# A change to a kernel

A Trainium2 kernel in Tile for eight cores. Each change is traced through the code before it is run; then its result is given, and at the end why.

## The inputs

From the reference program:

~~~python
kernel_name = 'mk_xattn_ffn_d1_seqx_r4_37f202'
~~~

The reference program's inputs, by name, type and shape, before any split over the cores:

~~~text
x: bfloat16 [8, 112, 256]
ctx_1024: bfloat16 [8, 375, 256]
L0_ffn_gate_w: bfloat16 [256, 8]
L0_ffn_w1: bfloat16 [8, 256, 1024]
L0_ffn_b1: bfloat16 [8, 1024]
L0_ffn_w2: bfloat16 [8, 1024, 256]
L0_ffn_b2: bfloat16 [8, 256]
~~~

## The kernel

This version passes the check below.

~~~python
from concourse import mybir
from concourse.replica_groups import CoreAddress, get_dma_mask_from_physical, logical_to_physical_core_id
F32 = mybir.dt.float32
F16 = mybir.dt.float16
BF = mybir.dt.bfloat16
U32 = mybir.dt.uint32
I32 = mybir.dt.int32
ACTF = mybir.ActivationFunctionType
OP = mybir.AluOpType
AX = mybir.AxisListType
T, D, V, E, FF = 112, 256, 375, 8, 1024
NB, JB = 3, 16
CAP = NB * JB
NB2 = 4
MW = 2 * NB * JB + 2
VP, VJ = 125, 3
G = E + 1
EPS = 1e-5
NARM = 512
ALL8 = ("core_a", "core_b", "hbm")
def input_shard_spec():
    return {
        "x": (ALL8, None, None),
        "ctx_1024": (ALL8, None, None),
        "L0_ffn_w1": (ALL8, None, None),
        "L0_ffn_b1": (ALL8, None),
        "L0_ffn_w2": (ALL8, None, None),
        "L0_ffn_b2": (ALL8, None),
    }
def peer_masks(chip, node):
    phys = [logical_to_physical_core_id(8 * chip + r, node) for r in range(8)]
    return [get_dma_mask_from_physical(phys[r], phys[0]) for r in range(1, 8)]
def kernel(tc, ins, outs):
    nc = tc.nc
    x_in, ctx_in = ins["x"], ins["ctx_1024"]
    gw_in = ins["L0_ffn_gate_w"]
    w1_in, b1_in, w2_in, b2_in = (ins["L0_ffn_" + n] for n in ("w1", "b1", "w2", "b2"))
    out = outs[0]
    pe, dve, act, pool = nc.tensor, nc.vector, nc.scalar, nc.gpsimd
    with (
        tc.sbuf_pool(name="sb", bufs=1) as sb,
        tc.psum_pool(name="psH", bufs=3) as psH,
        tc.psum_pool(name="psY", bufs=3) as psY,
        tc.psum_pool(name="psC", bufs=1) as psC,
    ):
        recv = sb.tile([128, E, MW], BF, name="recv")
        recv_t = recv[:, :, :2 * CAP].rearrange("p r (k i j) -> p r k i j", k=2, i=NB)
        recv2 = sb.tile([128, E, 2, NB2, JB], BF, name="recv2")
        yr2 = sb.tile([128, NB2, D], BF, name="yrb")
        every2 = sb.tile([T, E, D], BF, name="every2")
        yr = [sb.tile([128, D], BF, name=f"yr{i}") for i in range(NB)]
        near = sb.tile([T, 3, D], BF, name="near")
        far = sb.tile([T, 4, D], BF, name="far")
        shared = [recv[:], *[t[:] for t in yr], near[:], far[:], recv2[:], yr2[:], every2[:]]
        def dummies(n, ps=psY, cols=512):
            d_ps = ps.tile([128, 512], F32, name="d_ps", tag="y" if ps is psY else "h")
            for _ in range(n):
                pe.matmul(d_ps[:, :cols], lhsT=zeros[:, :128], rhs=zeros[:, :cols], start=True, stop=True)
        with (
            tc.collective(replica_groups=[list(range(8))], shared_outs=shared, sems=NB + 6) as cc,
            tc.manual_schedule(),
        ):
            x_sb = sb.tile([T, D], BF, name="x_sb")
            nc.sync.dma_start(out=x_sb[:], in_=x_in[0])
            ctx = sb.tile([VP, VJ, D], BF, name="ctx")
            nc.scalar.dma_start(out=ctx[:], in_=ctx_in[0].rearrange("(p j) d -> p j d", j=VJ))
            gw = sb.tile([128, 2, E], BF, name="gw")
            nc.sync.dma_start(out=gw[:], in_=gw_in[:, :].rearrange("(k p) e -> p k e", p=128))
            b1r = sb.tile([8, 128], BF, name="b1r")
            nc.sync.dma_start(out=b1r[:], in_=b1_in[0].rearrange("(c p) -> c p", p=128))
            b2r = sb.tile([1, D], BF, name="b2r")
            nc.sync.dma_start(out=b2r[:], in_=b2_in[:, :])
            w1 = sb.tile([128, 2, FF], BF, name="w1")
            nc.sync.dma_start(out=w1[:], in_=w1_in[0].rearrange("(k p) f -> p k f", p=128))
            w2 = sb.tile([128, 8, D], BF, name="w2")
            nc.sync.dma_start(out=w2[:], in_=w2_in[0].rearrange("(c p) d -> p c d", p=128))
            act.preload_act_table_set("natural_log_exp_and_others")
            zeros = sb.tile([128, 512], BF, name="zeros")
            dve.memset(zeros[:], 0.0)
            avg = sb.tile([128, 128], BF, name="avg")
            dve.memset(avg[:], 1.0 / D)
            ident = sb.tile([128, 128], BF, name="ident")
            pool.memset(ident[:], 1.0)
            pool.affine_select(out=ident[:], in_=ident[:], compare_op=OP.is_equal, fill=0.0,
                               base=0, pattern=[[-1, 128]], channel_multiplier=1)
            identh = sb.tile([128, 128], F16, name="identh")
            dve.tensor_copy(out=identh[:], in_=ident[:])
            mhalf = sb.tile([T, 1], F32, name="mhalf")
            dve.memset(mhalf[:], -0.5)
            ones_h = sb.tile([1, 128], F16, name="ones_h")
            dve.memset(ones_h[:], 1.0)
            ones_t = sb.tile([T, 128], F16, name="ones_t")
            dve.memset(ones_t[:], 1.0)
            ones_b = sb.tile([1, 128], BF, name="ones_b")
            dve.memset(ones_b[:], 1.0)
            gg = sb.tile([128, 2, 2, G], F16, name="gg")
            dve.memset(gg[:, :, 0, E:G], 1.0 / D)
            dve.memset(gg[:, :, 1, E:G], 0.0)
            utri = sb.tile([T, T], F16, name="utri")
            pool.memset(utri[:], 1.0)
            pool.affine_select(out=utri[:], in_=utri[:], compare_op=OP.is_ge, fill=0.0,
                               base=0, pattern=[[1, T]], channel_multiplier=-1)
            iota_e = sb.tile([T, E], U32, name="iota_e")
            pool.iota(iota_e[:], pattern=[[1, E]], base=0, channel_multiplier=0)
            base_e = sb.tile([1, E], F16, name="base_e")
            pool.iota(base_e[:], pattern=[[128, E]], base=0, channel_multiplier=0,
                      allow_small_or_imprecise_dtypes=True)
            dummies(6)
            st1 = sb.tile([T, 6], F32, name="st1")
            dve.bn_stats(out=st1[:], in_=x_sb[:])
            mv1 = sb.tile([T, 2], F32, name="mv1")
            dve.bn_aggr(out=mv1[:], in_=st1[:])
            xch = sb.tile([T, D], F16, name="xch")
            dve.tensor_scalar(out=xch[:], in0=x_sb[:], scalar1=mv1[:, 0:1], scalar2=None, op0=OP.subtract)
            xcl = sb.tile([T, D], F16, name="xcl")
            dve.scalar_tensor_tensor(out=xcl[:], in0=x_sb[:], scalar=mv1[:, 0:1], in1=xch[:],
                                     op0=OP.subtract, op1=OP.subtract)
            nmx1 = sb.tile([T, 1], F32, name="nmx1")
            rs1 = sb.tile([T, 1], F32, name="rs1")
            pool.tensor_scalar(out=rs1[:], in0=mv1[:, 1:2], scalar1=EPS, scalar2=None, op0=OP.add)
            pool.tensor_tensor(out=rs1[:], in0=rs1[:], in1=mhalf[:], op=OP.pow)
            nrs1 = sb.tile([T, 1], F32, name="nrs1")
            pool.tensor_scalar(out=nrs1[:], in0=rs1[:], scalar1=-1.0, scalar2=None, op0=OP.mult)
            pool.tensor_scalar(out=nmx1[:], in0=mv1[:, 0:1], scalar1=-1.0, scalar2=None, op0=OP.mult)
            iota_s = sb.tile([T, NB, E, JB], F16, name="iota_s")
            pool.iota(iota_s[:], pattern=[[JB, NB], [128, E], [1, JB]], base=1, channel_multiplier=0,
                      allow_small_or_imprecise_dtypes=True)
            ctxT = sb.tile([128, 2, VJ, VP], BF, name="ctxT")
            cps = [psH.tile([128, VJ, 128], BF, name="c_ps", tag="h") for _ in range(2)]
            xh_ps = psC.tile([128, 2, T], F16, name="xh_ps", tag="c0")
            for k in range(2):
                for j in range(VJ):
                    pe.transpose(cps[k][:, j, :VP], ctx[:, j, k * 128:(k + 1) * 128], ident[:VP, :VP])
                if k == 0:
                    for kk in range(2):
                        pe.transpose(xh_ps[:, kk, :], xch[:, kk * 128:(kk + 1) * 128], identh[:T, :T])
            gm_ps = psY.tile([128, E], F32, name="gm_ps", tag="y")
            for k in range(2):
                pe.matmul(gm_ps[:], lhsT=avg[:], rhs=gw[:, k, :], start=(k == 0), stop=(k == 1))
            xl_ps = psC.tile([128, 2, T], F16, name="xl_ps", tag="c1")
            for k in range(2):
                pe.transpose(xl_ps[:, k, :], xcl[:, k * 128:(k + 1) * 128], identh[:T, :T])
            dve.tensor_copy(out=ctxT[:, 0, :, :], in_=cps[0][:, :, :VP])
            act.copy(out=ctxT[:, 1, :, :], in_=cps[1][:, :, :VP])
            xhT = sb.tile([128, 2, T], F16, name="xhT")
            dve.tensor_copy(out=xhT[:], in_=xh_ps[:])
            xlT = sb.tile([128, 2, T], F16, name="xlT")
            act.copy(out=xlT[:], in_=xl_ps[:])
            s_ps = psH.tile([T, VJ, VP], F32, name="s_ps", tag="h")
            for n, (lhs, k) in enumerate(((xhT, 0), (xhT, 1), (xlT, 0), (xlT, 1))):
                pe.matmul(s_ps[:], lhsT=lhs[:, k, :], rhs=ctxT[:, k, :, :], start=(n == 0), stop=(n == 3))
            gc = sb.tile([128, 2, E], F32, name="gc")
            dve.tensor_tensor(out=gc[:], in0=gw[:], in1=gm_ps[:, None, :].broadcast_to([128, 2, E]), op=OP.subtract)
            dve.tensor_copy(out=gg[:, :, 0, :E], in_=gc[:])
            dve.tensor_tensor(out=gg[:, :, 1, :E], in0=gc[:], in1=gg[:, :, 0, :E], op=OP.subtract)
            cg_ps = psY.tile([VP, VJ, 2, G], F32, name="cg_ps", tag="y")
            for j in range(VJ):
                for k in range(2):
                    pe.matmul(cg_ps[:, j, :, :], lhsT=ctxT[:, k, j, :], rhs=gg[:, k, :, :], start=(k == 0), stop=(k == 1))
            xg_ps = psY.tile([T, 2, G], F32, name="xg_ps", tag="y")
            for k in range(2):
                pe.matmul(xg_ps[:], lhsT=xhT[:, k, :], rhs=gg[:, k, :, :], start=(k == 0), stop=False)
            for k in range(2):
                pe.matmul(xg_ps[:, 0, :], lhsT=xlT[:, k, :], rhs=gg[:, k, 0, :], start=False, stop=(k == 1))
            dummies(3, psH)
            nmx = sb.tile([T, 1], F32, name="nmx")
            junk = sb.tile([T, VJ, VP], BF, name="junk")
            dve.tensor_scalar(out=junk[:], in0=s_ps[:], scalar1=nrs1[:], scalar2=3.0e38,
                              op0=OP.mult, op1=OP.min, accum_out=nmx[:])
            prob = sb.tile([T, VJ, VP], F16, name="prob")
            ssum = sb.tile([T, 1], F32, name="ssum")
            act.activation(out=prob[:], in_=s_ps[:], func=ACTF.Exp, bias=nmx[:], scale=rs1[:], accum_out=ssum[:])
            cg = sb.tile([VP, VJ, G], F32, name="cg")
            dve.tensor_reduce(out=cg[:], in_=cg_ps[:].rearrange("p j h g -> p j g h"), op=OP.add, axis=AX.X)
            cgh = sb.tile([VP, VJ, G], F16, name="cgh")
            dve.tensor_copy(out=cgh[:], in_=cg[:])
            cgl = sb.tile([VP, VJ, G], F16, name="cgl")
            dve.tensor_tensor(out=cgl[:], in0=cg[:], in1=cgh[:], op=OP.subtract)
            xl = sb.tile([T, G], F32, name="xl")
            dve.tensor_reduce(out=xl[:], in_=xg_ps[:].rearrange("p h g -> p g h"), op=OP.add, axis=AX.X)
            pT_ps = psC.tile([VP, VJ, T], F16, name="pT_ps", tag="c0")
            for j in range(VJ):
                pe.transpose(pT_ps[:, j, :], prob[:, j, :], identh[:T, :T])
            rsum = sb.tile([T, 1], F32, name="rsum")
            dve.reciprocal(out=rsum[:], in_=ssum[:])
            dgh = sb.tile([T, T], F16, name="dgh")
            dve.tensor_scalar(out=dgh[:], in0=identh[:T, :T], scalar1=ssum[:], scalar2=None, op0=OP.mult)
            pT = sb.tile([VP, VJ, T], F16, name="pT")
            dve.tensor_copy(out=pT[:], in_=pT_ps[:])
            lp_ps = psC.tile([T, G], F32, name="lp_ps", tag="c1")
            for n, (g, j) in enumerate([(g, j) for g in (cgh, cgl) for j in range(VJ)]):
                pe.matmul(lp_ps[:], lhsT=pT[:, j, :], rhs=g[:, j, :], start=(n == 0), stop=(n == 5))
            u_ps = psY.tile([T, D], F32, name="u_ps", tag="y")
            pe.matmul(u_ps[:], lhsT=dgh[:], rhs=x_sb[:], start=True, stop=False)
            for j in range(VJ):
                pe.matmul(u_ps[:], lhsT=pT[:, j, :], rhs=ctx[:, j, :], start=False, stop=(j == VJ - 1))
            lg = sb.tile([T, G], F32, name="lg")
            dve.scalar_tensor_tensor(out=lg[:], in0=lp_ps[:], scalar=rsum[:], in1=xl[:], op0=OP.mult, op1=OP.add)
            mx8 = sb.tile([T, 8], F32, name="mx8")
            dve.max(out=mx8[:], in_=lg[:, :E])
            d2 = sb.tile([T, 1], F32, name="d2")
            dve.tensor_scalar(out=d2[:], in0=lg[:, E:G], scalar1=lg[:, E:G], scalar2=-1.0, op0=OP.mult, op1=OP.mult)
            ix8 = sb.tile([T, 8], U32, name="ix8")
            dve.max_index(out=ix8[:], in_max=mx8[:], in_values=lg[:, :E])
            nd2 = sb.tile([T, 1], F32, name="nd2")
            dve.tensor_scalar(out=nd2[:], in0=d2[:], scalar1=EPS, scalar2=None, op0=OP.add)
            oneh = sb.tile([T, E], F16, name="oneh")
            dve.tensor_tensor(out=oneh[:], in0=iota_e[:], in1=ix8[:, 0:1].broadcast_to([T, E]), op=OP.is_equal)
            m2 = sb.tile([T, 1], F32, name="m2")
            dve.tensor_tensor(out=m2[:], in0=lg[:, E:G], in1=mv1[:, 0:1], op=OP.add)
            pos_ps = psC.tile([T, E], F32, name="pos_ps", tag="c0")
            pe.matmul(pos_ps[:], lhsT=ones_h[:, :T], rhs=base_e[:], start=True, stop=False)
            pe.matmul(pos_ps[:], lhsT=utri[:], rhs=oneh[:], start=False, stop=True)
            cnt_ps = psC.tile([128, E], F32, name="cnt_ps", tag="c1")
            pe.matmul(cnt_ps[:], lhsT=ones_t[:], rhs=oneh[:], start=True, stop=True)
            sq = sb.tile([T, D], F32, name="sq")
            vs2 = sb.tile([T, 1], F32, name="vs2")
            act.activation(out=sq[:], in_=u_ps[:], func=ACTF.Square, bias=nmx1[:], scale=rsum[:], accum_out=vs2[:])
            lnv = sb.tile([T, 1], F32, name="lnv")
            act.activation(out=lnv[:], in_=vs2[:], func=ACTF.Ln, bias=nd2[:], scale=1.0 / D)
            rs2 = sb.tile([T, 1], F32, name="rs2")
            act.activation(out=rs2[:], in_=lnv[:], func=ACTF.Exp, scale=-0.5)
            x2 = sb.tile([T, D], F32, name="x2")
            act.activation(out=x2[:], in_=u_ps[:], func=ACTF.Copy, scale=rsum[:])
            junk8 = sb.tile([T, E], F32, name="junk8")
            slot = sb.tile([T, 1], F32, name="slot")
            dve.tensor_tensor_reduce(out=junk8[:], in0=pos_ps[:], in1=oneh[:], scale=1.0, scalar=0.0,
                                     op0=OP.mult, op1=OP.add, accum_out=slot[:])
            xc2 = sb.tile([T, D], F16, name="xc2")
            dve.tensor_scalar(out=xc2[:], in0=u_ps[:], scalar1=rsum[:], scalar2=m2[:], op0=OP.mult, op1=OP.subtract)
            P = sb.tile([T, NB, E, JB], F16, name="P")
            dve.tensor_scalar(out=P[:], in0=iota_s[:], scalar1=slot[:], scalar2=rs2[:], op0=OP.is_equal, op1=OP.mult)
            msg = sb.tile([128, E, MW], BF, name="msg")
            msg_t = msg[:, :, :2 * CAP].rearrange("p r (k i j) -> p r k i j", k=2, i=NB)
            cnt8 = sb.tile([128, E], F32, name="cnt8")
            dve.max(out=cnt8[:], in_=cnt_ps[:])
            dve.tensor_copy(out=msg[:, :, 2 * CAP:], in_=cnt8[:, None, 0:1].broadcast_to([128, E, 2]))
            dummies(3, psH)
            for k in range(2):
                g_ps = psH.tile([128, NB, E, JB], F32, name="g_ps", tag="h")
                pe.matmul(g_ps[:], lhsT=xc2[:, k * 128:(k + 1) * 128], rhs=P[:], start=True, stop=True)
                dst = msg_t[:, :, k, :, :].rearrange("p e i j -> p i e j")
                if k == 0:
                    dve.tensor_copy(out=dst, in_=g_ps[:])
                else:
                    act.copy(out=dst, in_=g_ps[:])
            cc.remote_dma_broadcast_einops(recv[:], msg[:], remote_sem=cc.sems[0], rearrange="R p S f -> S p R f")
            cc.wait_inc(cc.sems[0], 16, acquire=[recv[:]])
            nb = sb.tile([T, 1], F32, name="nb")
            dve.tensor_scalar(out=nb[:], in0=mx8[:, 0:1], scalar1=rs2[:], scalar2=-1.0, op0=OP.mult, op1=OP.mult)
            wsum = sb.tile([T, 1], F32, name="wsum")
            act.activation(out=junk8[:], in_=lg[:, :E], func=ACTF.Exp, bias=nb[:], scale=rs2[:], accum_out=wsum[:])
            b1T_ps = psC.tile([128, 8], BF, name="b1T_ps", tag="c1")
            pe.transpose(b1T_ps[:], b1r[:], ident[:8, :8])
            b1T = sb.tile([128, 8], F32, name="b1T")
            dve.tensor_copy(out=b1T[:], in_=b1T_ps[:])
            wt = sb.tile([T, 1], F32, name="wt")
            dve.tensor_tensor(out=wsum[:], in0=wsum[:], in1=rs2[:], op=OP.mult)
            dve.reciprocal(out=wt[:], in_=wsum[:])
            act.preload_act_table(ACTF.Gelu)
            y_ps = [psY.tile([128, D], F32, name=f"y_ps{i}", tag="y") for i in range(NB)]
            for i in range(NB):
                pe.matmul(y_ps[i][:], lhsT=ones_b[:], rhs=b2r[:], start=True, stop=False)
            PT = sb.tile([128, NB, T], F16, name="PT")
            pt_ps = psC.tile([128, NB, T], F16, name="pt_ps", tag="c0")
            for i in range(NB):
                pe.transpose(pt_ps[:, i, :], P[:, i, :, :], identh[:T, :T])
            dve.tensor_copy(out=PT[:], in_=pt_ps[:])
            most = sb.tile([1, E], F32, name="most")
            dve.tensor_copy(out=most[:], in_=recv[0:1, :, 2 * CAP])
            dve.max(out=most[:], in_=most[:])
            most_i = sb.tile([1, 1], I32, name="most_i")
            dve.tensor_copy(out=most_i[:], in_=most[:, 0:1])
            hT = [sb.tile([128, NB, 128], BF, name=f"hT{c}") for c in range(8)]
            def up(c):
                h_ps = psH.tile([128, NB, E, JB], F32, name="h_ps", tag="h")
                for k in range(2):
                    pe.matmul(h_ps[:], lhsT=w1[:, k, c * 128:(c + 1) * 128],
                              rhs=recv_t[:, :, k, :, :].rearrange("p r i j -> p i r j"),
                              start=(k == 0), stop=(k == 1))
                act.activation(out=hT[c][:], in_=h_ps[:].rearrange("p i r j -> p i (r j)"),
                               func=ACTF.Gelu, bias=b1T[:, c:c + 1], scale=1.0)
            def down(c, blocks):
                for i in blocks:
                    pe.matmul(y_ps[i][:], lhsT=hT[c][:, i, :], rhs=w2[:, c, :], start=False, stop=(c == 7))
            for c in range(8):
                up(c)
                if c >= 2:
                    down(c - 2, range(NB - 1))
            for i in range(NB - 1):
                down(6, [i])
                down(7, [i])
            for c in range(8):
                down(c, [NB - 1])
            yb = [sb.tile([128, D], BF, name=f"yb{i}") for i in range(NB)]
            o_ps = psC.tile([T, D], F32, name="o_ps", tag="c1")
            for i in range(NB):
                dve.tensor_copy(out=yb[i][:], in_=y_ps[i][:])
                cc.remote_dma_broadcast_einops(yr[i][:], yb[i][:], remote_sem=cc.sems[1 + i],
                                               rearrange="R (S a) f -> S (R a) f")
                cc.wait_inc(cc.sems[1 + i], 16, acquire=[yr[i][:]])
            for i in range(NB):
                pe.matmul(o_ps[:], lhsT=PT[:, i, :], rhs=yr[i][:], start=(i == 0), stop=(i == NB - 1))
            res = sb.tile([T, D], BF, name="res")
            dve.scalar_tensor_tensor(out=res[:], in0=o_ps[:], scalar=wt[:], in1=x2[:], op0=OP.mult, op1=OP.add)
            masks = [bin(m).count("1") for m in peer_masks(0, 0)]
            for arm in tc.SwitchCoreId([mybir.EngineType.Pool, mybir.EngineType.SP], n=NARM):
                rank = arm.logical % 8
                if rank == 0:
                    nc.sync.dma_start(out=out[0], in_=res[:])
                    cc.wait_inc(cc.sems[NB + 1], sum(masks[:3]), acquire=[near[:]])
                    nc.sync.dma_start(out=out[1:4, :, :].rearrange("r p f -> p r f"), in_=near[:])
                    cc.wait_inc(cc.sems[NB + 2], sum(masks[3:]), acquire=[far[:]])
                    nc.sync.dma_start(out=out[4:, :, :].rearrange("r p f -> p r f"), in_=far[:])
                else:
                    phys = logical_to_physical_core_id(arm.logical - rank, arm.node_id_4)
                    to = CoreAddress.from_physical(phys)
                    dst = near[:, rank - 1, :] if rank < 4 else far[:, rank - 4, :]
                    cc.remote_dma(dst, res[:], remote_sem=cc.sems[NB + 1 + rank // 4], pid=to.pnc,
                                  routing_id=to.rid, dma_engine_mask=get_dma_mask_from_physical(arm.pa.phys, phys))
            over = nc.values_load(most_i[0:1, 0:1])
            with tc.If(over > CAP):
                base = sb.tile([T, D], F32, name="base")
                dve.scalar_tensor_tensor(out=base[:], in0=o_ps[:], scalar=wt[:], in1=x2[:], op0=OP.mult, op1=OP.add)
                iota2 = sb.tile([T, NB2, E, JB], F16, name="iota2")
                pool.iota(iota2[:], pattern=[[JB, NB2], [128, E], [1, JB]], base=CAP + 1, channel_multiplier=0,
                          allow_small_or_imprecise_dtypes=True)
                P2 = sb.tile([T, NB2, E, JB], F16, name="P2")
                dve.tensor_scalar(out=P2[:], in0=iota2[:], scalar1=slot[:], scalar2=rs2[:],
                                  op0=OP.is_equal, op1=OP.mult)
                msg2 = sb.tile([128, E, 2, NB2, JB], BF, name="msg2")
                for k in range(2):
                    g_ps = psH.tile([128, NB2, E, JB], F32, name="g2_ps", tag="h")
                    pe.matmul(g_ps[:], lhsT=xc2[:, k * 128:(k + 1) * 128], rhs=P2[:], start=True, stop=True)
                    dve.tensor_copy(out=msg2[:, :, k, :, :].rearrange("p e i j -> p i e j"), in_=g_ps[:])
                cc.remote_dma_broadcast_einops(recv2[:].rearrange("p r k i j -> p r (k i j)"),
                                               msg2[:].rearrange("p s k i j -> p s (k i j)"),
                                               remote_sem=cc.sems[NB + 3], rearrange="R p S f -> S p R f")
                cc.wait_inc(cc.sems[NB + 3], 16, acquire=[recv2[:]])
                PT2 = sb.tile([128, NB2, T], F16, name="PT2")
                pt_ps = psC.tile([128, NB2, T], F16, name="pt2_ps", tag="c0")
                for i in range(NB2):
                    pe.transpose(pt_ps[:, i, :], P2[:, i, :, :], identh[:T, :T])
                dve.tensor_copy(out=PT2[:], in_=pt_ps[:])
                y2_ps = [psY.tile([128, 2, D], F32, name=f"y2_ps{i}", tag="y") for i in range(2)]
                hT2 = [sb.tile([128, NB2, 128], BF, name=f"hTb{c}") for c in range(8)]
                for c in range(8):
                    h_ps = psH.tile([128, NB2, E, JB], F32, name="h2_ps", tag="h")
                    for k in range(2):
                        pe.matmul(h_ps[:], lhsT=w1[:, k, c * 128:(c + 1) * 128],
                                  rhs=recv2[:, :, k, :, :].rearrange("p r i j -> p i r j"),
                                  start=(k == 0), stop=(k == 1))
                    act.activation(out=hT2[c][:], in_=h_ps[:].rearrange("p i r j -> p i (r j)"),
                                   func=ACTF.Gelu, bias=b1T[:, c:c + 1], scale=1.0)
                for i in range(NB2):
                    pe.matmul(y2_ps[i // 2][:, i % 2, :], lhsT=ones_b[:], rhs=b2r[:], start=True, stop=False)
                    for c in range(8):
                        pe.matmul(y2_ps[i // 2][:, i % 2, :], lhsT=hT2[c][:, i, :], rhs=w2[:, c, :],
                                  start=False, stop=(c == 7))
                yb2 = sb.tile([128, NB2, D], BF, name="yb2")
                for i in range(2):
                    dve.tensor_copy(out=yb2[:, 2 * i:2 * i + 2, :], in_=y2_ps[i][:])
                cc.remote_dma_broadcast_einops(yr2[:].rearrange("p i d -> p (i d)"),
                                               yb2[:].rearrange("p i d -> p (i d)"), remote_sem=cc.sems[NB + 4],
                                               rearrange="R (S a) f -> S (R a) f")
                cc.wait_inc(cc.sems[NB + 4], 16, acquire=[yr2[:]])
                o2_ps = psY.tile([T, D], F32, name="o2_ps", tag="y")
                for i in range(NB2):
                    pe.matmul(o2_ps[:], lhsT=PT2[:, i, :], rhs=yr2[:, i, :], start=(i == 0), stop=(i == NB2 - 1))
                res2 = sb.tile([T, D], BF, name="res2")
                dve.scalar_tensor_tensor(out=res2[:], in0=o2_ps[:], scalar=wt[:], in1=base[:],
                                         op0=OP.mult, op1=OP.add)
                cc.remote_dma_broadcast_einops(every2[:], res2[:], remote_sem=cc.sems[NB + 5],
                                               repeat="R p f -> S p R f")
                cc.wait_inc(cc.sems[NB + 5], 16, acquire=[every2[:]])
                nc.sync.dma_start(out=out[:, :, :].rearrange("r p f -> p r f"), in_=every2[:])
~~~

## The check

Each version is built for the chip and then run in the instruction-level simulator with its race detector on. The run must end, and the outputs must be finite and agree with the reference within bounds. A version can fail by a data race, a semaphore race, a deadlock, NaN or inf, wrong values, a read of memory that it has not written, or a refusal by the build. The simulator fills memory that was never written with NaN and refuses most reads of bytes that still belong to an earlier tile. Tile gives a tile its slot at its first write; tiles of one tag take their slots in the order in which the code first writes them, while other ready work may be reordered; a deadlock over slots is found when the kernel is built.

## Change 1, to the kernel above

~~~diff
--- before.py
+++ after.py
@@ -12,7 +12,7 @@
 NB, JB = 3, 16
 CAP = NB * JB
 NB2 = 4
-MW = 2 * NB * JB + 2
+H = D // 2
 VP, VJ = 125, 3
 G = E + 1
 EPS = 1e-5
@@ -43,21 +43,21 @@
         tc.psum_pool(name="psY", bufs=3) as psY,
         tc.psum_pool(name="psC", bufs=1) as psC,
     ):
-        recv = sb.tile([128, E, MW], BF, name="recv")
-        recv_t = recv[:, :, :2 * CAP].rearrange("p r (k i j) -> p r k i j", k=2, i=NB)
+        recv = [sb.tile([128, E, CAP + 2 * k], BF, name=f"recv{k}") for k in range(2)]
         recv2 = sb.tile([128, E, 2, NB2, JB], BF, name="recv2")
         yr2 = sb.tile([128, NB2, D], BF, name="yrb")
         every2 = sb.tile([T, E, D], BF, name="every2")
-        yr = [sb.tile([128, D], BF, name=f"yr{i}") for i in range(NB)]
+        yr = [sb.tile([128, D], BF, name=f"yr{i}") for i in range(NB - 1)]
+        yl = [sb.tile([128, H], BF, name=f"yl{h}") for h in range(2)]
         near = sb.tile([T, 3, D], BF, name="near")
         far = sb.tile([T, 4, D], BF, name="far")
-        shared = [recv[:], *[t[:] for t in yr], near[:], far[:], recv2[:], yr2[:], every2[:]]
+        shared = [t[:] for t in (*recv, *yr, *yl)] + [near[:], far[:], recv2[:], yr2[:], every2[:]]
         def dummies(n, ps=psY, cols=512):
             d_ps = ps.tile([128, 512], F32, name="d_ps", tag="y" if ps is psY else "h")
             for _ in range(n):
                 pe.matmul(d_ps[:, :cols], lhsT=zeros[:, :128], rhs=zeros[:, :cols], start=True, stop=True)
         with (
-            tc.collective(replica_groups=[list(range(8))], shared_outs=shared, sems=NB + 6) as cc,
+            tc.collective(replica_groups=[list(range(8))], shared_outs=shared, sems=NB + 7) as cc,
             tc.manual_schedule(),
         ):
             x_sb = sb.tile([T, D], BF, name="x_sb")
@@ -172,10 +172,9 @@
             act.activation(out=prob[:], in_=s_ps[:], func=ACTF.Exp, bias=nmx[:], scale=rs1[:], accum_out=ssum[:])
             cg = sb.tile([VP, VJ, G], F32, name="cg")
             dve.tensor_reduce(out=cg[:], in_=cg_ps[:].rearrange("p j h g -> p j g h"), op=OP.add, axis=AX.X)
-            cgh = sb.tile([VP, VJ, G], F16, name="cgh")
-            dve.tensor_copy(out=cgh[:], in_=cg[:])
-            cgl = sb.tile([VP, VJ, G], F16, name="cgl")
-            dve.tensor_tensor(out=cgl[:], in0=cg[:], in1=cgh[:], op=OP.subtract)
+            cgs = sb.tile([VP, VJ, 2, G], F16, name="cgs")
+            dve.tensor_copy(out=cgs[:, :, 0, :], in_=cg[:])
+            dve.tensor_tensor(out=cgs[:, :, 1, :], in0=cg[:], in1=cgs[:, :, 0, :], op=OP.subtract)
             xl = sb.tile([T, G], F32, name="xl")
             dve.tensor_reduce(out=xl[:], in_=xg_ps[:].rearrange("p h g -> p g h"), op=OP.add, axis=AX.X)
             pT_ps = psC.tile([VP, VJ, T], F16, name="pT_ps", tag="c0")
@@ -187,15 +186,17 @@
             dve.tensor_scalar(out=dgh[:], in0=identh[:T, :T], scalar1=ssum[:], scalar2=None, op0=OP.mult)
             pT = sb.tile([VP, VJ, T], F16, name="pT")
             dve.tensor_copy(out=pT[:], in_=pT_ps[:])
-            lp_ps = psC.tile([T, G], F32, name="lp_ps", tag="c1")
-            for n, (g, j) in enumerate([(g, j) for g in (cgh, cgl) for j in range(VJ)]):
-                pe.matmul(lp_ps[:], lhsT=pT[:, j, :], rhs=g[:, j, :], start=(n == 0), stop=(n == 5))
+            lp_ps = psC.tile([T, 2, G], F32, name="lp_ps", tag="c1")
+            for j in range(VJ):
+                pe.matmul(lp_ps[:], lhsT=pT[:, j, :], rhs=cgs[:, j, :, :], start=(j == 0), stop=(j == VJ - 1))
             u_ps = psY.tile([T, D], F32, name="u_ps", tag="y")
             pe.matmul(u_ps[:], lhsT=dgh[:], rhs=x_sb[:], start=True, stop=False)
             for j in range(VJ):
                 pe.matmul(u_ps[:], lhsT=pT[:, j, :], rhs=ctx[:, j, :], start=False, stop=(j == VJ - 1))
+            lp = sb.tile([T, G], F32, name="lp")
+            dve.tensor_reduce(out=lp[:], in_=lp_ps[:].rearrange("p h g -> p g h"), op=OP.add, axis=AX.X)
             lg = sb.tile([T, G], F32, name="lg")
-            dve.scalar_tensor_tensor(out=lg[:], in0=lp_ps[:], scalar=rsum[:], in1=xl[:], op0=OP.mult, op1=OP.add)
+            dve.scalar_tensor_tensor(out=lg[:], in0=lp[:], scalar=rsum[:], in1=xl[:], op0=OP.mult, op1=OP.add)
             mx8 = sb.tile([T, 8], F32, name="mx8")
             dve.max(out=mx8[:], in_=lg[:, :E])
             d2 = sb.tile([T, 1], F32, name="d2")
@@ -220,8 +221,6 @@
             act.activation(out=lnv[:], in_=vs2[:], func=ACTF.Ln, bias=nd2[:], scale=1.0 / D)
             rs2 = sb.tile([T, 1], F32, name="rs2")
             act.activation(out=rs2[:], in_=lnv[:], func=ACTF.Exp, scale=-0.5)
-            x2 = sb.tile([T, D], F32, name="x2")
-            act.activation(out=x2[:], in_=u_ps[:], func=ACTF.Copy, scale=rsum[:])
             junk8 = sb.tile([T, E], F32, name="junk8")
             slot = sb.tile([T, 1], F32, name="slot")
             dve.tensor_tensor_reduce(out=junk8[:], in0=pos_ps[:], in1=oneh[:], scale=1.0, scalar=0.0,
@@ -230,22 +229,26 @@
             dve.tensor_scalar(out=xc2[:], in0=u_ps[:], scalar1=rsum[:], scalar2=m2[:], op0=OP.mult, op1=OP.subtract)
             P = sb.tile([T, NB, E, JB], F16, name="P")
             dve.tensor_scalar(out=P[:], in0=iota_s[:], scalar1=slot[:], scalar2=rs2[:], op0=OP.is_equal, op1=OP.mult)
-            msg = sb.tile([128, E, MW], BF, name="msg")
-            msg_t = msg[:, :, :2 * CAP].rearrange("p r (k i j) -> p r k i j", k=2, i=NB)
+            msg = [sb.tile([128, E, CAP + 2 * k], BF, name=f"msg{k}") for k in range(2)]
             cnt8 = sb.tile([128, E], F32, name="cnt8")
             dve.max(out=cnt8[:], in_=cnt_ps[:])
-            dve.tensor_copy(out=msg[:, :, 2 * CAP:], in_=cnt8[:, None, 0:1].broadcast_to([128, E, 2]))
-            dummies(3, psH)
-            for k in range(2):
-                g_ps = psH.tile([128, NB, E, JB], F32, name="g_ps", tag="h")
-                pe.matmul(g_ps[:], lhsT=xc2[:, k * 128:(k + 1) * 128], rhs=P[:], start=True, stop=True)
-                dst = msg_t[:, :, k, :, :].rearrange("p e i j -> p i e j")
-                if k == 0:
-                    dve.tensor_copy(out=dst, in_=g_ps[:])
-                else:
-                    act.copy(out=dst, in_=g_ps[:])
-            cc.remote_dma_broadcast_einops(recv[:], msg[:], remote_sem=cc.sems[0], rearrange="R p S f -> S p R f")
-            cc.wait_inc(cc.sems[0], 16, acquire=[recv[:]])
+            dve.tensor_copy(out=msg[1][:, :, CAP:], in_=cnt8[:, None, 0:1].broadcast_to([128, E, 2]))
+            dummies(4, psH)
+            for k in range(2):
+                for half in range(2):
+                    es = slice(4 * half, 4 * half + 4)
+                    ps, tag = (psY, "y") if k + half == 2 else (psH, "h")
+                    g_ps = ps.tile([128, NB, 4, JB], F32, name="g_ps", tag=tag)
+                    pe.matmul(g_ps[:], lhsT=xc2[:, k * 128:(k + 1) * 128], rhs=P[:, :, es, :], start=True, stop=True)
+                    dst = msg[k][:, es, :CAP].rearrange("p e (i j) -> p i e j", i=NB)
+                    if half == 0:
+                        dve.tensor_copy(out=dst, in_=g_ps[:])
+                    else:
+                        act.copy(out=dst, in_=g_ps[:])
+                cc.remote_dma_broadcast_einops(recv[k][:], msg[k][:], remote_sem=cc.sems[0], rearrange="R p S f -> S p R f")
+            cc.wait_inc(cc.sems[0], 32, acquire=[t[:] for t in recv])
+            x2 = sb.tile([T, D], F32, name="x2")
+            dve.tensor_scalar(out=x2[:], in0=u_ps[:], scalar1=rsum[:], scalar2=None, op0=OP.mult)
             nb = sb.tile([T, 1], F32, name="nb")
             dve.tensor_scalar(out=nb[:], in0=mx8[:, 0:1], scalar1=rs2[:], scalar2=-1.0, op0=OP.mult, op1=OP.mult)
             wsum = sb.tile([T, 1], F32, name="wsum")
@@ -258,16 +261,17 @@
             dve.tensor_tensor(out=wsum[:], in0=wsum[:], in1=rs2[:], op=OP.mult)
             dve.reciprocal(out=wt[:], in_=wsum[:])
             act.preload_act_table(ACTF.Gelu)
-            y_ps = [psY.tile([128, D], F32, name=f"y_ps{i}", tag="y") for i in range(NB)]
-            for i in range(NB):
-                pe.matmul(y_ps[i][:], lhsT=ones_b[:], rhs=b2r[:], start=True, stop=False)
+            y_ps = [psY.tile([128, D], F32, name=f"y_ps{i}", tag="y") for i in range(NB - 1)]
             PT = sb.tile([128, NB, T], F16, name="PT")
             pt_ps = psC.tile([128, NB, T], F16, name="pt_ps", tag="c0")
             for i in range(NB):
                 pe.transpose(pt_ps[:, i, :], P[:, i, :, :], identh[:T, :T])
             dve.tensor_copy(out=PT[:], in_=pt_ps[:])
+            dummies(3, psH)
+            for i in range(NB - 1):
+                pe.matmul(y_ps[i][:], lhsT=ones_b[:], rhs=b2r[:], start=True, stop=False)
             most = sb.tile([1, E], F32, name="most")
-            dve.tensor_copy(out=most[:], in_=recv[0:1, :, 2 * CAP])
+            dve.tensor_copy(out=most[:], in_=recv[1][0:1, :, CAP])
             dve.max(out=most[:], in_=most[:])
             most_i = sb.tile([1, 1], I32, name="most_i")
             dve.tensor_copy(out=most_i[:], in_=most[:, 0:1])
@@ -276,52 +280,69 @@
                 h_ps = psH.tile([128, NB, E, JB], F32, name="h_ps", tag="h")
                 for k in range(2):
                     pe.matmul(h_ps[:], lhsT=w1[:, k, c * 128:(c + 1) * 128],
-                              rhs=recv_t[:, :, k, :, :].rearrange("p r i j -> p i r j"),
+                              rhs=recv[k][:, :, :CAP].rearrange("p r (i j) -> p i r j", i=NB),
                               start=(k == 0), stop=(k == 1))
                 act.activation(out=hT[c][:], in_=h_ps[:].rearrange("p i r j -> p i (r j)"),
                                func=ACTF.Gelu, bias=b1T[:, c:c + 1], scale=1.0)
-            def down(c, blocks):
-                for i in blocks:
+            def down(c):
+                for i in range(NB - 1):
                     pe.matmul(y_ps[i][:], lhsT=hT[c][:, i, :], rhs=w2[:, c, :], start=False, stop=(c == 7))
+            def last(c, h):
+                pe.matmul(l_ps[h][:], lhsT=hT[c][:, NB - 1, :], rhs=w2[:, c, h * H:(h + 1) * H],
+                          start=False, stop=(c == 7))
             for c in range(8):
                 up(c)
                 if c >= 2:
-                    down(c - 2, range(NB - 1))
+                    down(c - 2)
+            down(6)
+            l_ps = [psY.tile([128, H], F32, name="l_ps0", tag="y"), psH.tile([128, H], F32, name="l_ps1", tag="h")]
+            for h in range(2):
+                pe.matmul(l_ps[h][:], lhsT=ones_b[:], rhs=b2r[:, h * H:(h + 1) * H], start=True, stop=False)
+            for c in range(4):
+                last(c, 0)
+            down(7)
+            for h in range(2):
+                for c in range(0 if h else 4, 8):
+                    last(c, h)
+            parts = [(y_ps[0], yr[0]), (y_ps[1], yr[1]), (l_ps[0], yl[0]), (l_ps[1], yl[1])]
+            for n, (ps, dst) in enumerate(parts):
+                yb = sb.tile(list(dst.shape), BF, name=f"yb{n}")
+                dve.tensor_copy(out=yb[:], in_=ps[:])
+                cc.remote_dma_broadcast_einops(dst[:], yb[:], remote_sem=cc.sems[1 + n],
+                                               rearrange="R (S a) f -> S (R a) f")
+                cc.wait_inc(cc.sems[1 + n], 16, acquire=[dst[:]])
+            o_ps = [psC.tile([T, H], F32, name=f"o_ps{h}", tag=f"c{h}") for h in range(2)]
             for i in range(NB - 1):
-                down(6, [i])
-                down(7, [i])
-            for c in range(8):
-                down(c, [NB - 1])
-            yb = [sb.tile([128, D], BF, name=f"yb{i}") for i in range(NB)]
-            o_ps = psC.tile([T, D], F32, name="o_ps", tag="c1")
-            for i in range(NB):
-                dve.tensor_copy(out=yb[i][:], in_=y_ps[i][:])
-                cc.remote_dma_broadcast_einops(yr[i][:], yb[i][:], remote_sem=cc.sems[1 + i],
-                                               rearrange="R (S a) f -> S (R a) f")
-                cc.wait_inc(cc.sems[1 + i], 16, acquire=[yr[i][:]])
-            for i in range(NB):
-                pe.matmul(o_ps[:], lhsT=PT[:, i, :], rhs=yr[i][:], start=(i == 0), stop=(i == NB - 1))
+                for h in range(2):
+                    pe.matmul(o_ps[h][:], lhsT=PT[:, i, :], rhs=yr[i][:, h * H:(h + 1) * H], start=(i == 0), stop=False)
             res = sb.tile([T, D], BF, name="res")
-            dve.scalar_tensor_tensor(out=res[:], in0=o_ps[:], scalar=wt[:], in1=x2[:], op0=OP.mult, op1=OP.add)
+            for h in range(2):
+                pe.matmul(o_ps[h][:], lhsT=PT[:, NB - 1, :], rhs=yl[h][:], start=False, stop=True)
+                dve.scalar_tensor_tensor(out=res[:, h * H:(h + 1) * H], in0=o_ps[h][:], scalar=wt[:],
+                                         in1=x2[:, h * H:(h + 1) * H], op0=OP.mult, op1=OP.add)
             masks = [bin(m).count("1") for m in peer_masks(0, 0)]
             for arm in tc.SwitchCoreId([mybir.EngineType.Pool, mybir.EngineType.SP], n=NARM):
                 rank = arm.logical % 8
                 if rank == 0:
                     nc.sync.dma_start(out=out[0], in_=res[:])
-                    cc.wait_inc(cc.sems[NB + 1], sum(masks[:3]), acquire=[near[:]])
+                    cc.wait_inc(cc.sems[NB + 2], 2 * sum(masks[:3]), acquire=[near[:]])
                     nc.sync.dma_start(out=out[1:4, :, :].rearrange("r p f -> p r f"), in_=near[:])
-                    cc.wait_inc(cc.sems[NB + 2], sum(masks[3:]), acquire=[far[:]])
+                    cc.wait_inc(cc.sems[NB + 3], 2 * sum(masks[3:]), acquire=[far[:]])
                     nc.sync.dma_start(out=out[4:, :, :].rearrange("r p f -> p r f"), in_=far[:])
                 else:
                     phys = logical_to_physical_core_id(arm.logical - rank, arm.node_id_4)
                     to = CoreAddress.from_physical(phys)
                     dst = near[:, rank - 1, :] if rank < 4 else far[:, rank - 4, :]
-                    cc.remote_dma(dst, res[:], remote_sem=cc.sems[NB + 1 + rank // 4], pid=to.pnc,
-                                  routing_id=to.rid, dma_engine_mask=get_dma_mask_from_physical(arm.pa.phys, phys))
+                    for h in range(2):
+                        part = slice(h * H, (h + 1) * H)
+                        cc.remote_dma(dst[:, part], res[:, part], remote_sem=cc.sems[NB + 2 + rank // 4], pid=to.pnc,
+                                      routing_id=to.rid, dma_engine_mask=get_dma_mask_from_physical(arm.pa.phys, phys))
             over = nc.values_load(most_i[0:1, 0:1])
             with tc.If(over > CAP):
                 base = sb.tile([T, D], F32, name="base")
-                dve.scalar_tensor_tensor(out=base[:], in0=o_ps[:], scalar=wt[:], in1=x2[:], op0=OP.mult, op1=OP.add)
+                for h in range(2):
+                    dve.scalar_tensor_tensor(out=base[:, h * H:(h + 1) * H], in0=o_ps[h][:], scalar=wt[:],
+                                             in1=x2[:, h * H:(h + 1) * H], op0=OP.mult, op1=OP.add)
                 iota2 = sb.tile([T, NB2, E, JB], F16, name="iota2")
                 pool.iota(iota2[:], pattern=[[JB, NB2], [128, E], [1, JB]], base=CAP + 1, channel_multiplier=0,
                           allow_small_or_imprecise_dtypes=True)
@@ -335,10 +356,10 @@
                     dve.tensor_copy(out=msg2[:, :, k, :, :].rearrange("p e i j -> p i e j"), in_=g_ps[:])
                 cc.remote_dma_broadcast_einops(recv2[:].rearrange("p r k i j -> p r (k i j)"),
                                                msg2[:].rearrange("p s k i j -> p s (k i j)"),
-                                               remote_sem=cc.sems[NB + 3], rearrange="R p S f -> S p R f")
-                cc.wait_inc(cc.sems[NB + 3], 16, acquire=[recv2[:]])
+                                               remote_sem=cc.sems[NB + 4], rearrange="R p S f -> S p R f")
+                cc.wait_inc(cc.sems[NB + 4], 16, acquire=[recv2[:]])
                 PT2 = sb.tile([128, NB2, T], F16, name="PT2")
-                pt_ps = psC.tile([128, NB2, T], F16, name="pt2_ps", tag="c0")
+                pt_ps = psH.tile([128, NB2, T], F16, name="pt2_ps", tag="h")
                 for i in range(NB2):
                     pe.transpose(pt_ps[:, i, :], P2[:, i, :, :], identh[:T, :T])
                 dve.tensor_copy(out=PT2[:], in_=pt_ps[:])
@@ -357,20 +378,20 @@
                     for c in range(8):
                         pe.matmul(y2_ps[i // 2][:, i % 2, :], lhsT=hT2[c][:, i, :], rhs=w2[:, c, :],
                                   start=False, stop=(c == 7))
-                yb2 = sb.tile([128, NB2, D], BF, name="yb2")
+                yb2 = sb.tile([128, NB2, D], BF, name="ybb")
                 for i in range(2):
                     dve.tensor_copy(out=yb2[:, 2 * i:2 * i + 2, :], in_=y2_ps[i][:])
                 cc.remote_dma_broadcast_einops(yr2[:].rearrange("p i d -> p (i d)"),
-                                               yb2[:].rearrange("p i d -> p (i d)"), remote_sem=cc.sems[NB + 4],
+                                               yb2[:].rearrange("p i d -> p (i d)"), remote_sem=cc.sems[NB + 5],
                                                rearrange="R (S a) f -> S (R a) f")
-                cc.wait_inc(cc.sems[NB + 4], 16, acquire=[yr2[:]])
+                cc.wait_inc(cc.sems[NB + 5], 16, acquire=[yr2[:]])
                 o2_ps = psY.tile([T, D], F32, name="o2_ps", tag="y")
                 for i in range(NB2):
                     pe.matmul(o2_ps[:], lhsT=PT2[:, i, :], rhs=yr2[:, i, :], start=(i == 0), stop=(i == NB2 - 1))
                 res2 = sb.tile([T, D], BF, name="res2")
                 dve.scalar_tensor_tensor(out=res2[:], in0=o2_ps[:], scalar=wt[:], in1=base[:],
                                          op0=OP.mult, op1=OP.add)
-                cc.remote_dma_broadcast_einops(every2[:], res2[:], remote_sem=cc.sems[NB + 5],
+                cc.remote_dma_broadcast_einops(every2[:], res2[:], remote_sem=cc.sems[NB + 6],
                                                repeat="R p f -> S p R f")
-                cc.wait_inc(cc.sems[NB + 5], 16, acquire=[every2[:]])
+                cc.wait_inc(cc.sems[NB + 6], 16, acquire=[every2[:]])
                 nc.sync.dma_start(out=out[:, :, :].rearrange("r p f -> p r f"), in_=every2[:])
~~~

### Trace

1. The hunks, in order.
- `MW` goes and `H = D // 2` (128) arrives. `recv` becomes two tiles `[128, 8, 48]` and `[128, 8, 50]`; the last `yr` becomes two `yl` of `[128, 128]`; semaphores grow from 9 to 10.
- `cgh`/`cgl` merge into `cgs [VP, 3, 2, 9]`, and `lp_ps` becomes `[T, 2, G]` (tag c1), reduced into `lp`.
- `x2` moves from ScalarE to VectorE, after the `sems[0]` wait.
- `msg` is split in two, with four `g_ps` tiles of 192 columns (three in tag h, one in tag y), two broadcasts and a wait of 32.
- `y_ps` shrinks to two tiles; bias matmuls move and a dummy block is added.
- `recv[k]` feeds `up`; `l_ps` takes one y and one h slot; four result broadcasts follow; `o_ps` is split over c0 and c1.
- The final sends are split by halves, with waits doubled.
- In the `If`: `base` by halves, `pt2_ps` to tag h, `yb2` named `ybb`, semaphores shifted by one.

2. Semaphore indices. `sems=NB + 7` gives 0 to 9. `sems[0]` serves `recv`; `cc.sems[1 + n]` with n = 0..3 gives 1..4; `NB + 2 + rank // 4` gives 5 for ranks 1–3 and 6 for ranks 4–7; the `If` uses 7, 8, 9. The rank-0 waits name 5 and 6. No index is shared by two purposes and none reaches 10.

3. Can the shared `sems[0]` be met early? The old single broadcast was awaited with 16. The two new broadcasts total 32 at each receiver, and the wait is `cc.wait_inc(cc.sems[0], 32, acquire=[t[:] for t in recv])`. The Trainium skill's DMA page warns that two DMAs in flight on one semaphore can let one's increments fill the other's count. That needs a threshold below the full sum. Here the threshold is the sum, so every increment of both must have arrived, and no later increment to index 0 exists. There is no intermediate wait of 16. Closed.

4. The same question for `near` and `far`. Each non-zero rank sends `for h in range(2)` with the same mask, so it adds twice its mask's population count. The waits are `2 * sum(masks[:3])` and `2 * sum(masks[3:])`, the full sums. Destinations `dst[:, part]` are columns 0:128 and 128:256 of that rank's row, together covering D. Both source halves are written by the `res` operations before the switch. Closed.

5. Contents of `msg`. For k = 0, half 0 writes experts 0–3 and half 1 experts 4–7, columns 0–47: the tile's whole width of 48. For k = 1 the same, plus `msg[1][:, :, CAP:]` for columns 48–49 from `cnt8`. Nothing is left NaN. The destination view `p i e j` is 3 × 4 × 16, equal to `g_ps`. The moving operand `P[:, :, es, :]` is `[112, 3, 4, 16]`, 192 columns, under 512. The reader `recv[1][0:1, :, CAP]` takes column 48, which holds the count. `up` reads `recv[k][:, :, :CAP]` split as i, j with i = 3, the order in which it was written. Closed by the two `tensor_copy`/`act.copy` branches.

6. Tag y, three slots. First writes in order: d_ps, gm_ps, cg_ps, xg_ps, u_ps, g_ps (k = 1, half = 1, the only case with `k + half == 2`), y_ps0, y_ps1, l_ps0. The first seven take 0, 1, 2, 0, 1, 2, 0. Does `g_ps` wait on anything late? It needs cg_ps, read by the `cg` reduction long before. Then y_ps0 needs xg_ps, read into `xl`. y_ps1 and l_ps0 take the slots of u_ps, whose last reader is now the moved `x2`, and of g_ps (1,1), as these come free. On VectorE `x2` depends on `u_ps` and `rsum` and stands before every VectorE read of `recv`. The matmul on `y_ps[1]` is written later, so the wait is satisfiable. g_ps (1,1) is read by `act.copy` before the broadcast. No cycle.

7. Tag h, three slots. Around the message: d_ps, g(0,0), g(0,1), g(1,0), d_ps, eight h_ps, l_ps1. g(1,0) can wait only for earlier dummies, which have no reader; the later d_ps waits for a g copy. Each h_ps is released by its Gelu. l_ps1's first write is the bias matmul after `up(7)`; it needs at latest the slot of an h_ps read by a Gelu already written. PE then waits on ScalarE, which waits on matmuls issued earlier and on `b1T`, copied earlier on VectorE. No cycle.

8. Tags c0 and c1, one slot each. c0 runs xh_ps, pT_ps, pos_ps, pt_ps, o_ps0; pt_ps ends with `dve.tensor_copy(out=PT[:], in_=pt_ps[:])`. c1 runs xl_ps, lp_ps, cnt_ps, b1T_ps, o_ps1; lp_ps ends with the `lp` reduction, which VectorE executes before `lg`, `oneh` and so before the `cnt_ps` matmul. Both o_ps tiles stay live for `base` in the `If`. A second c0 user there would deadlock; `pt2_ps` has been moved to `psH.tile(... tag="h")`, 4 × 112 × 2 = 896 bytes, within one bank. In the `If`, tag y holds y2_ps0, y2_ps1 and o2_ps, three slots, once y_ps0, y_ps1 and l_ps0 were copied to `yb`. Closed.

9. Accumulation flags. `lp_ps` has one group of three matmuls, each over all 18 columns: start at j = 0, stop at j = 2, contributions cgh and cgl side by side, added by the reduction. The sum equals the old six-matmul one up to rounding order. `l_ps[0]`: bias with start, `last(c, 0)` for c = 0..3, `down(7)` elsewhere, then c = 4..7 with stop at 7. `l_ps[1]`: bias, then c = 0..7. `y_ps`: down 0..5 in the loop, then 6 and 7. Each c is used once. The skill's PSUM page says a first matmul clears written bits over its bank; do interleaved groups share one? The l_ps and y_ps tiles are distinct slots, and o_ps0 and o_ps1 lie in c0 and c1, so no group clears another's bits.

10. The result path. `parts` pairs y_ps0/yr0, y_ps1/yr1 at 256 columns and l_ps0/yl0, l_ps1/yl1 at 128, with `yb` taking `dst.shape`. Each wait of 16 has its own semaphore and acquires its own tile. `o_ps[h]` adds `yr[i][:, h * H:(h + 1) * H]` for i = 0, 1 and `yl[h]` for block 2 with `PT[:, NB - 1, :]`: the same three terms. VectorE reads o_ps0 while PE writes o_ps1 in another bank, so no collision there.

11. Names. `recv0`, `recv1` do not meet `recv2`; `msg0`, `msg1` do not meet `msg2`. `yb0`..`yb3` would meet the old `yb2` in the `If`, which is renamed `ybb`. `l_ps` is bound before the first `last` call. Removed names `recv_t`, `msg_t`, `cgh`, `cgl`, `MW` have no remaining printed use.

12. Operands. `x2` is a VectorE `tensor_scalar` with a PSUM input and an fp32 `[T, 1]` scalar, output fp32 SBUF: one PSUM tensor input, legal. `lg` reads `lp` and `xl` from SBUF. The `lp` reduction reads PSUM, which VectorE may do. SBUF growth is small.

13. How remote descriptors are capped per arm or ring is not printed. The extra transfers are one per non-zero rank, one for the message and one for the results; nothing shown makes them exceed a limit. Weighing everything, no fault was found. The riskiest new access is the read of both `recv` tiles behind one shared semaphore, closed by the wait at the full 32; next is tag c0 held through the `If`, closed by moving `pt2_ps`. The forecast is a pass.

Verdict before the run: it passes the check (chance of passing: 84 in 100).

### Result

The version passed the check.

## Why change 1 passed

A near version deadlocked:

~~~text
concourse.bass_interp.DeadlockException: Deadlock detected!
Tile pt2_ps_1707 (needed by I-1708, InstMatmult from kernel.py::364) is waiting for a slot of tag 'c0' of pool 'psC' (bufs=1); all of that tag's slots are held by o_ps0_454.
If the tiles on a line above must be live at the same time, raise bufs= for their tag or give some of them another tag.
Core 0, ins I-1709, InstMatmult from kernel.py::364 deadlocked waiting for instruction I-1708, InstMatmult from kernel.py::364 to start in instruction I-1709
Core 0, ins I-1710, InstMatmult from kernel.py::364 deadlocked waiting for instruction I-1708, InstMatmult from kernel.py::364 to start in instruction I-1710
[cut]
~~~

From that version to this one:

~~~diff
--- before.py
+++ after.py
@@ -360,5 +360,5 @@
                 cc.wait_inc(cc.sems[NB + 4], 16, acquire=[recv2[:]])
                 PT2 = sb.tile([128, NB2, T], F16, name="PT2")
-                pt_ps = psC.tile([128, NB2, T], F16, name="pt2_ps", tag="c0")
+                pt_ps = psH.tile([128, NB2, T], F16, name="pt2_ps", tag="h")
                 for i in range(NB2):
                     pe.transpose(pt_ps[:, i, :], P2[:, i, :, :], identh[:T, :T])
~~~

The riskiest spot is tag `c0` of `psC`, which has one slot (`bufs=1`). The change splits the result over both one-slot tags: `o_ps = [psC.tile([T, H], F32, name=f"o_ps{h}", tag=f"c{h}") for h in range(2)]`. `o_ps0` now takes `c0`, and the `base` lines inside `tc.If(over > CAP)` read it again.

In the earlier kernel the single `o_ps` used only `c1`. The last `c0` user there, `pt_ps`, was copied to `PT` before the `If`, so `pt2_ps` found `c0` free.

The near version kept `pt2_ps` in `c0`. Its message says `pt2_ps_1707` waits for that tag's slot while `o_ps0_454` holds it. The later transposes I-1709 and I-1710 wait on I-1708.

`base` is written before the transposes, so its reads alone would not explain the hold. Likely a tile written outside the `If` and read inside it gives its slot back only after the `If`; the message shows the holder, not the release point.

The passing line is `pt_ps = psH.tile([128, NB2, T], F16, name="pt2_ps", tag="h")`. That tag has three slots, whose tiles from before the `If` are not read inside it. The deciding rule, one live tile per slot, comes from the message and the code.

On a chip. No chip run of this version is shown, and a pass in the simulator leaves that open.

The trace in hindsight. Step 8 decided it: it found `o_ps` live into the `If`, said a second `c0` user there would deadlock, and named the move to `psH`, which the near run confirms. It did not say why the slot stays held after `base`, which precedes the transposes.

Step 13 left the descriptor limits open as not printed; the result settles them for the build and the simulator only. The count of 32 on `sems[0]` in step 3 is right: two pushes of 16.

To carry over. When a change moves an accumulator that is written outside an `If` and that its body still reads into a one-slot PSUM tag, list every tile of that tag first written inside that body; as long as the body reads the accumulator, it needs another tag or one more slot (`bufs=`), even if the accumulator's read stands earlier in the body.
